# Conditioned, masked linear-attention layer with layer norms and residual output

A Trainium2 kernel in raw Bass, and a series of changes to it. Each change is traced through the code, then its result is given.

The kernel handles the rows in `G` groups of 512, and `steps` runs a software pipeline in which iteration `i` normalizes group `i + 1` (`N`), projects group `i` (`F`), computes attention for group `i - 1` (`B`) and finishes group `i - 2` (`O`). PE does every projection, transpose and attention product into eight PSUM banks (`bt`, `be`, `bk_`, `bv_`); Vector and Scalar evacuate the results and, with Pool, transform them, and SP loads and stores `x_all`. Both softmaxes subtract a maximum, and their sums come from a column of ones in `v_s`. Projections in float32r use high and low halves of each operand. All order between engines, and reuse of every buffer and bank, rests on counting semaphores whose awaited counts, within the pipeline, grow with the group number.

## The inputs

The reference program's inputs, by name, type and shape:

~~~text
x: float32 [128, 64, 256]
cond_2048: float32 [128, 512]
mask_BxSx1_fk1: float32 [128, 64, 1]
L0_cond_ln_w: float32 [256]
L0_cond_ln_b: float32 [256]
L0_cond_Wq: float32 [256, 256]
L0_cond_bq: float32 [256]
L0_cond_Wk: float32 [256, 256]
L0_cond_bk: float32 [256]
L0_cond_Wv: float32 [256, 256]
L0_cond_bv: float32 [256]
L0_cond_W_emb: float32 [512, 512]
L0_cond_b_emb: float32 [512]
L0_cond_ln2_w: float32 [256]
L0_cond_ln2_b: float32 [256]
L0_cond_W_out: float32 [256, 256]
L0_cond_b_out: float32 [256]
~~~

## The kernel

This version passes the check below.

~~~python
import numpy as np
import concourse.bass as bass
from concourse import mybir
from contextlib import ExitStack
def build_layer(nc, x, cond_t, mask_cols, mask_rows, ln_w, ln_b, wq, bq, wk, bk, wv, bv, w_emb, b_emb,
                ln2_w, ln2_b, w_out, b_out, out):
    fp32 = mybir.dt.float32
    f32r = mybir.dt.float32r
    ALU = mybir.AluOpType
    ACT = mybir.ActivationFunctionType
    AX = mybir.AxisListType
    P = 128
    ROWS, D = x.shape
    BATCH, SEQ = mask_rows.shape
    HEADS = 8
    DH = D // HEADS
    C = D // P
    HC = HEADS // C
    GT = 512
    G = ROWS // GT
    T = GT // P
    GB = GT // SEQ
    E = cond_t.shape[0]
    EC = E // P
    AW = DH + 1
    EPS = 1e-5
    ctx = ExitStack()
    with ctx:
        def sb(name, shape, dt=fp32):
            return ctx.enter_context(nc.sbuf_tensor(name, shape, dt))
        def sem(name):
            return ctx.enter_context(nc.semaphore(name))
        x_all = sb("x_all", [P, G, T * D])
        w_qv_hi = sb("w_qv_hi", [P, C, 2 * D], f32r)
        w_qv_lo = sb("w_qv_lo", [P, C, 2 * D], f32r)
        w_k_hi = sb("w_k_hi", [P, C, D], f32r)
        w_k_lo = sb("w_k_lo", [P, C, D], f32r)
        w_o_hi = sb("w_o_hi", [P, C, D], f32r)
        w_o_lo = sb("w_o_lo", [P, C, D], f32r)
        bo_all = sb("bo_all", [P, D])
        ident = sb("ident", [P, P])
        mod_scale = sb("mod_scale", [P, C, BATCH])
        mod_shift = sb("mod_shift", [P, C, BATCH])
        mask_c = sb("mask_c", [P, ROWS // P])
        n_row = sb("n_row", [2, ROWS], f32r)
        ones2 = sb("ones2", [2, P], f32r)
        neg_half = sb("neg_half", [P, T])
        emb = sb("emb", [P, 2 * C, BATCH])
        lnw = sb("lnw", [P, C])
        lnb = sb("lnb", [P, C])
        ln2w = sb("ln2w", [P, C])
        ln2b = sb("ln2b", [P, C])
        b_e = sb("b_e", [P, 2 * C])
        brow = sb("brow", [1, 3 * D])
        fold = sb("fold", [P, C, P])
        inv_row = sb("inv_row", [1, P])
        mask_r = sb("mask_r", [P, SEQ])
        n_hi = sb("n_hi", [P, SEQ], f32r)
        n_lo = sb("n_lo", [P, SEQ], f32r)
        xstat = sb("xstat", [P, T, 6])
        xmv = sb("xmv", [P, T, 2])
        xr = sb("xr", [P, 4, T])
        xhat = sb("xhat", [P, 2, T, D])
        xt_hi = sb("xt_hi", [P, C, GT], f32r)
        xt_lo = sb("xt_lo", [P, C, GT], f32r)
        kmax = sb("kmax", [P, C, GB])
        k_t = sb("k_t", [P, 2, C, GT])
        qmax = sb("qmax", [P, T, HEADS])
        q_s = sb("q_s", [P, 2, T, D])
        v_s = sb("v_s", [P, 2, T, HEADS, AW])
        e_k = sb("e_k", [P, T, D])
        kv = sb("kv", [P, GB, C, HC * AW])
        rk = sb("rk", [P, 2, GB // 2, C])
        q_t = sb("q_t", [P, C, GT])
        rq = sb("rq", [P, T, HEADS])
        y_s = sb("y_s", [P, T, D])
        ystat = sb("ystat", [P, T, 6])
        ymv = sb("ymv", [P, T, 2])
        yr = sb("yr", [P, 4, T])
        z_s = sb("z_s", [P, C, GT])
        th = sb("th", [P, C, GT])
        h_s = sb("h_s", [P, C, GT])
        h_hi = sb("h_hi", [P, C, GT], f32r)
        h_lo = sb("h_lo", [P, C, GT], f32r)
        w_qv = q_t
        w_o = y_s[:, 0:C, :]
        w_k = y_s[:, C:2 * C, :]
        w_e = k_t[:, :, :, :].rearrange("p a c n -> p (a c) n")
        cond = th[:, 0, :].rearrange("p (c b) -> p c b", c=EC)
        tanh_c = th[:, 1, :].rearrange("p (c b) -> p c b", c=EC)
        def bank(name):
            return ctx.enter_context(nc.psum_tensor(name, [P, 512], fp32))
        bt = [bank("bt0"), bank("bt1")]
        be = [bank("be0"), bank("be1")]
        bk_ = [bank("bk0"), bank("bk1")]
        bv_ = [bank("bv0"), bank("bv1")]
        bqv = bv_ + bk_
        w_in = sem("w_in")
        m_in = sem("m_in")
        c_in = sem("c_in")
        n_rows_in = sem("n_rows_in")
        x_in = [sem("x_in0"), sem("x_in1")]
        stored = sem("stored")
        pool_init = sem("pool_init")
        id_zero = sem("id_zero")
        fold_ready = sem("fold_ready")
        beta_done = sem("beta_done")
        tanh_c_ready = sem("tanh_c_ready")
        silu_c_ready = sem("silu_c_ready")
        emb_done = sem("emb_done")
        n_ready = sem("n_ready")
        setup_v = sem("setup_v")
        weights_ready = sem("weights_ready")
        mod_ready = sem("mod_ready")
        xstat_d = sem("xstat_d")
        xmv_d = sem("xmv_d")
        xr_d = sem("xr_d")
        xhat_d = sem("xhat_d")
        xt_d = sem("xt_d")
        hi_d = sem("hi_d")
        lo_d = sem("lo_d")
        k_d = sem("k_d")
        kmax_d = sem("kmax_d")
        ksub_d = sem("ksub_d")
        kexp_d = sem("kexp_d")
        qv_d = sem("qv_d")
        v_d = sem("v_d")
        qmax_d = sem("qmax_d")
        qsub_d = sem("qsub_d")
        qexp_d = sem("qexp_d")
        ekt_d = sem("ekt_d")
        ek_d = sem("ek_d")
        att_d = sem("att_d")
        rk_d = sem("rk_d")
        kv_d = sem("kv_d")
        eqt_d = sem("eqt_d")
        qt_d = sem("qt_d")
        y_d = sem("y_d")
        rq_d = sem("rq_d")
        ys_d = sem("ys_d")
        ystat_d = sem("ystat_d")
        ymv_d = sem("ymv_d")
        yr_d = sem("yr_d")
        yhat_d = sem("yhat_d")
        yhat_a_d = sem("yhat_a_d")
        yt_d = sem("yt_d")
        zs_d = sem("zs_d")
        z_d = sem("z_d")
        th_d = sem("th_d")
        h_d = sem("h_d")
        hhi_d = sem("hhi_d")
        hlo_d = sem("hlo_d")
        xb_d = sem("xb_d")
        o_d = sem("o_d")
        res_d = sem("res_d")
        block = ctx.enter_context(nc.Block())
        def wait(eng, s, n):
            if isinstance(n, int) and n <= 0:
                return
            eng.wait_ge(s, n)
        def wait_apart(eng, s, n):
            wait(eng, s, n)
            if not isinstance(n, int):
                eng.nop(nofuse=True)
        def steps(eng, body):
            def at(i):
                body(i, i % 2, i + 1 < G, 0 <= i < G, 0 <= i - 1 < G, 0 <= i - 2 < G)
            for i in (-1, 0, 1, 2):
                at(i)
            with eng.Fori(1, G // 2 - 1) as turn:
                body(2 * turn + 1, 1, True, True, True, True)
                body(2 * turn + 2, 0, True, True, True, True)
            for i in range(G - 1, G + 2):
                at(i)
        x_h = x.rearrange("(g t p) d -> g p t d", t=T, p=P)
        o_h = out.rearrange("(g t p) d -> g p t d", t=T, p=P)
        def group_of(tensor, g):
            return tensor[:, g:g + 1, :] if isinstance(g, int) else tensor[:, bass.ds(g, 1), :]
        def span(g, n):
            return slice(g * n, g * n + n) if isinstance(g, int) else bass.ds(g * n, n)
        @block.sync
        def _(sp):
            def load_x(g, parity):
                sp.dma_start(group_of(x_all, g).rearrange("p g (t d) -> p (g t) d", t=T),
                             x_h[span(g, 1)].rearrange("g p t d -> p (g t) d")).then_inc(x_in[parity], 16)
            load_x(0, 0)
            sp.dma_start(w_qv[:, :, 0:D], wq.rearrange("(c p) n -> p c n", p=P)).then_inc(w_in, 16)
            sp.dma_start(w_qv[:, :, D:2 * D], wv.rearrange("(c p) n -> p c n", p=P)).then_inc(w_in, 16)
            sp.dma_start(w_k, wk.rearrange("(c p) n -> p c n", p=P)).then_inc(w_in, 16)
            load_x(1, 1)
            sp.dma_start(w_o, w_out.rearrange("(c p) n -> p c n", p=P)).then_inc(w_in, 16)
            sp.dma_start(bo_all[:, :], b_out[None, :].broadcast_to([P, D])).then_inc(w_in, 16)
            def store(g):
                wait(sp, res_d, 2 * g + 2)
                sp.dma_start(o_h[span(g, 1)].rearrange("g p t d -> p (g t) d"),
                             group_of(x_all, g).rearrange("p g (t d) -> p (g t) d", t=T)).then_inc(stored, 16)
            def body(i, par, N, F, B, O):
                if N and not (isinstance(i, int) and i < 1):
                    wait(sp, xstat_d, 4 * i)
                    load_x(i + 1, 1 - par)
                if O and not (isinstance(i, int) and i < 3):
                    store(i - 3)
            steps(sp, body)
            store(G - 1)
            sp.wait_ge(stored, 16 * G)
        @block.gpsimd
        def _(pool):
            for dst, src in ((lnw, ln_w), (lnb, ln_b), (ln2w, ln2_w), (ln2b, ln2_b), (b_e, b_emb)):
                pool.dma_start(dst[:, :], src).then_inc(m_in, 16)
            pool.dma_start(brow[:, 0:D], bq[None, :]).then_inc(m_in, 16)
            pool.dma_start(brow[:, D:2 * D], bv[None, :]).then_inc(m_in, 16)
            pool.dma_start(brow[:, 2 * D:3 * D], bk[None, :]).then_inc(m_in, 16)
            pool.dma_start(mask_c[:, :], mask_cols).then_inc(m_in, 16)
            pool.dma_start(mask_r[:, :], mask_rows).then_inc(m_in, 16)
            pool.memset(ident[:, :], 0.0).then_inc(id_zero, 1)
            pool.memset(neg_half[:, :], -0.5).then_inc(pool_init, 1)
            pool.wait_ge(id_zero, 1)
            pool.affine_select(out=ident[:, :], in_=ident[:, :], compare_op=ALU.not_equal, fill=1.0, base=0,
                               pattern=[[-1, P]], channel_multiplier=1).then_inc(pool_init, 1)
            pool.memset(inv_row[:, :], 1.0 / D).then_inc(pool_init, 1)
            pool.memset(ones2[:, :].bitcast(fp32), 1.0).then_inc(pool_init, 1)
            pool.memset(v_s[:, :, :, :, DH:AW], 1.0).then_inc(pool_init, 1)
            pool.memset(kv[:, :, :, :], 0.0).then_inc(pool_init, 1)
            def body(i, par, N, F, B, O):
                if O:
                    g = i - 2
                    if isinstance(g, int) and g == 0:
                        pool.wait_ge(mod_ready, C)
                    for c in range(C):
                        wait(pool, zs_d, 2 * g + c + 1)
                        nc.gpsimd.tensor_tensor(
                            z_s[:, c, :].rearrange("p (b s) -> p b s", s=SEQ),
                            z_s[:, c, :].rearrange("p (b s) -> p b s", s=SEQ),
                            mod_shift[:, c, span(g, GB)].unsqueeze(2).broadcast_to([P, GB, SEQ]),
                            ALU.add).then_inc(z_d, 1)
                if N:
                    g = i + 1
                    if isinstance(g, int) and g == 0:
                        pool.wait_ge(pool_init, 1)
                    wait(pool, xhat_d, 4 * g)
                    wait_apart(pool, xmv_d, 4 * g + 4)
                    nc.gpsimd.tensor_scalar(xr[:, 0, :], xmv[:, :, 1], 1.0, EPS, ALU.mult, ALU.add).then_inc(xr_d, 1)
                    wait(pool, xr_d, 4 * g + 1)
                    nc.gpsimd.tensor_tensor(xr[:, 1, :], xr[:, 0, :], neg_half[:, :], ALU.pow).then_inc(xr_d, 1)
                    wait(pool, xr_d, 4 * g + 2)
                    nc.gpsimd.tensor_tensor(xr[:, 2, :], xmv[:, :, 0], xr[:, 1, :], ALU.mult).then_inc(xr_d, 1)
                    wait_apart(pool, xr_d, 4 * g + 3)
                    nc.gpsimd.tensor_scalar(xr[:, 3, :], xr[:, 2, :], -1.0, 1.0, ALU.mult, ALU.add).then_inc(xr_d, 1)
                if F:
                    g = i
                    if isinstance(g, int) and g == 0:
                        pool.wait_ge(w_in, 80)
                    wait(pool, xhat_d, 4 * g + 4)
                    xg = group_of(x_all, g).rearrange("p g (t d) -> p (g t) d", t=T)
                    nc.gpsimd.tensor_tensor(xg, xg, bo_all[:, :].unsqueeze(1).broadcast_to([P, T, D]),
                                            ALU.add).then_inc(xb_d, 1)
                if O:
                    g = i - 2
                    for c in range(C):
                        wait(pool, hhi_d, 2 * g + c + 1)
                        wait(pool, o_d, 2 * g)
                        nc.gpsimd.tensor_tensor(h_lo[:, c, :], h_s[:, c, :], h_hi[:, c, :].bitcast(fp32),
                                                ALU.subtract).then_inc(hlo_d, 1)
                if B:
                    g = i - 1
                    wait(pool, yhat_d, 2 * g)
                    wait(pool, yhat_a_d, 2 * g)
                    wait_apart(pool, ymv_d, 4 * g + 4)
                    nc.gpsimd.tensor_scalar(yr[:, 0, :], ymv[:, :, 1], 1.0, EPS, ALU.mult, ALU.add).then_inc(yr_d, 1)
                    wait(pool, yr_d, 4 * g + 1)
                    nc.gpsimd.tensor_tensor(yr[:, 1, :], yr[:, 0, :], neg_half[:, :], ALU.pow).then_inc(yr_d, 1)
                    wait(pool, yr_d, 4 * g + 2)
                    nc.gpsimd.tensor_tensor(yr[:, 2, :], ymv[:, :, 0], yr[:, 1, :], ALU.mult).then_inc(yr_d, 1)
                    wait_apart(pool, yr_d, 4 * g + 3)
                    nc.gpsimd.tensor_scalar(yr[:, 3, :], yr[:, 2, :], -1.0, 0.0, ALU.mult, ALU.add).then_inc(yr_d, 1)
                    wait_apart(pool, yr_d, 4 * g + 4)
                    for t in (0, 1):
                        nc.gpsimd.tensor_scalar(y_s[:, t, :], y_s[:, t, :], yr[:, 1, t:t + 1], yr[:, 3, t:t + 1],
                                                ALU.mult, ALU.add).then_inc(yhat_d, 1)
            steps(pool, body)
        @block.scalar
        def _(act):
            act.dma_start(cond[:, :, :], cond_t.rearrange("(c p) b -> p c b", p=P)).then_inc(c_in, 16)
            act.dma_start(w_e[:, :, :], w_emb.rearrange("(c p) n -> p c n", p=P)).then_inc(c_in, 16)
            act.wait_ge(c_in, 32)
            nc.scalar.activation(tanh_c[:, :, :], cond[:, :, :], ACT.Tanh, scale=0.5).then_inc(tanh_c_ready, 1)
            act.wait_ge(n_ready, 2)
            act.dma_start(n_row[0:1, :].bitcast(fp32).rearrange("o (b s) -> o b s", s=SEQ),
                          n_hi[:, :].bitcast(fp32)).then_inc(n_rows_in, 16)
            act.dma_start(n_row[1:2, :].bitcast(fp32).rearrange("o (b s) -> o b s", s=SEQ),
                          n_lo[:, :].bitcast(fp32)).then_inc(n_rows_in, 16)
            def v_tile(i, par, t):
                wait(act, qv_d, 4 * i + t + 1)
                if t == 0:
                    wait(act, att_d, i - 1)
                nc.scalar.activation(v_s[:, par, t, :, 0:DH],
                                     bqv[t][:, D:2 * D].rearrange("p (h d) -> p h d", d=DH), ACT.Copy,
                                     scale=mask_c[:, i * T + t:i * T + t + 1] if isinstance(i, int)
                                     else mask_c[:, bass.ds(i * T + t, 1)]).then_inc(v_d, 1)
            def kv_blocks(g, e):
                wait(act, rk_d, 2 * g + e + 1)
                if e == 0:
                    wait(act, y_d, 4 * g)
                for h in range(HC):
                    rows = slice(h * DH, h * DH + DH)
                    nc.scalar.activation(
                        kv[rows, e:GB:2, :, h * AW:h * AW + AW],
                        be[e][rows, 0:GB // 2 * C * AW].rearrange("p (b c n) -> p b c n", c=C, n=AW),
                        ACT.Copy).then_inc(kv_d, 1)
            def body(i, par, N, F, B, O):
                if F:
                    for c in range(C):
                        wait(act, xt_d, 2 * i + c + 1)
                        wait(act, qv_d, 4 * i)
                        nc.scalar.activation(xt_hi[:, c, :], bt[c][:, :], ACT.Copy).then_inc(hi_d, 1)
                if B:
                    g = i - 1
                    for e in range(2):
                        wait(act, ekt_d, 2 * g + e + 1)
                        wait(act, att_d, g)
                        nc.scalar.activation(e_k[:, 2 * e:2 * e + 2, :].rearrange("p t d -> p (t d)"), be[e][:, :],
                                             ACT.Copy).then_inc(ek_d, 1)
                if O:
                    g = i - 2
                    for c in range(C):
                        wait(act, z_d, 2 * g + c + 1)
                        wait(act, h_d, 2 * g)
                        nc.scalar.activation(th[:, c, :], z_s[:, c, :], ACT.Tanh, scale=0.5).then_inc(th_d, 1)
                if F:
                    for c in range(C):
                        wait(act, ksub_d, 2 * i + c + 1)
                        nc.scalar.activation(k_t[:, par, c, :], k_t[:, par, c, :], ACT.Exp).then_inc(kexp_d, 1)
                if B:
                    kv_blocks(i - 1, 0)
                    kv_blocks(i - 1, 1)
                if F:
                    v_tile(i, par, 0)
                    v_tile(i, par, 1)
                if O:
                    g = i - 2
                    for c in range(C):
                        wait(act, h_d, 2 * g + c + 1)
                        wait(act, o_d, 2 * g)
                        nc.scalar.activation(h_hi[:, c, :], h_s[:, c, :], ACT.Copy).then_inc(hhi_d, 1)
                if N:
                    g = i + 1
                    wait(act, xr_d, 4 * g + 4)
                    wait(act, xt_d, 2 * g - 2)
                    for t in range(T):
                        nc.scalar.activation(xhat[:, 1 - par, t, :],
                                             group_of(x_all, g)[:, :, t * D:t * D + D].rearrange("p g n -> p (g n)"),
                                             ACT.Identity, scale=xr[:, 1, t:t + 1],
                                             bias=xr[:, 3, t:t + 1]).then_inc(xhat_d, 1)
                if F:
                    v_tile(i, par, 2)
                    v_tile(i, par, 3)
                if B:
                    g = i - 1
                    wait(act, yr_d, 4 * g + 4)
                    for t in (2, 3):
                        nc.scalar.activation(y_s[:, t, :], y_s[:, t, :], ACT.Identity, scale=yr[:, 1, t:t + 1],
                                             bias=yr[:, 3, t:t + 1]).then_inc(yhat_a_d, 1)
                if F:
                    for e in range(2):
                        wait(act, qsub_d, 4 * i + 2 * e + 2)
                        q2 = q_s[:, par, 2 * e:2 * e + 2, :].rearrange("p t d -> p (t d)")
                        nc.scalar.activation(q2, q2, ACT.Exp).then_inc(qexp_d, 1)
            act.wait_ge(m_in, 160)
            steps(act, body)
        @block.vector
        def _(dve):
            done = [0]
            def link(ins):
                done[0] += 1
                ins.then_inc(setup_v, 1)
                dve.wait_ge(setup_v, done[0])
            def x_stats(g, parity):
                first = isinstance(g, int)
                wait(dve, x_in[parity], 16 * (g // 2 + 1) if first else 8 * (g - parity) + 16)
                wait(dve, xr_d, 4 * g)
                for t in range(T):
                    nc.vector.bn_stats(xstat[:, t, :], group_of(x_all, g)[:, :, t * D:t * D + D]
                                       .rearrange("p g n -> p (g n)")).then_inc(xstat_d, 1)
                for t in range(T):
                    wait_apart(dve, xstat_d, 4 * g + t + 1)
                    nc.vector.bn_aggr(xmv[:, t, :], xstat[:, t, :]).then_inc(xmv_d, 1)
            def setup():
                dve.wait_ge(m_in, 160)
                dve.wait_ge(pool_init, 6)
                link(nc.vector.tensor_tensor(lnb[:, :], lnb[:, :], lnw[:, :], ALU.subtract))
                link(nc.vector.memset(fold[:, :, :], 1.0))
                for c in range(C):
                    nc.vector.tensor_scalar(fold[:, c, :], fold[:, c, :], lnb[:, c:c + 1], 1.0 / D,
                                            ALU.mult, ALU.mult).then_inc(fold_ready, 1)
                link(nc.vector.tensor_scalar(mask_r[:, :], mask_r[:, :], -1.0, 1.0, ALU.mult, ALU.add))
                link(nc.vector.tensor_scalar(mask_r[:, :], mask_r[:, :], -1000000.0, None, ALU.mult))
                nc.vector.tensor_copy(n_hi[:, :], mask_r[:, :]).then_inc(n_ready, 1)
                dve.wait_ge(n_ready, 1)
                nc.vector.tensor_tensor(n_lo[:, :], mask_r[:, :], n_hi[:, :].bitcast(fp32),
                                        ALU.subtract).then_inc(n_ready, 1)
                dve.wait_ge(w_in, 80)
                dve.wait_ge(beta_done, 1)
                for c in range(C):
                    link(nc.vector.scalar_tensor_tensor(w_qv[:, c, :], w_qv[:, c, :], lnw[:, c:c + 1], bv_[0][:, :],
                                                        ALU.mult, ALU.add))
                    link(nc.vector.scalar_tensor_tensor(w_k[:, c, :], w_k[:, c, :], lnw[:, c:c + 1],
                                                        bk_[0][:, 0:D], ALU.mult, ALU.add))
                link(nc.vector.tensor_scalar(w_o, w_o, 0.5, None, ALU.mult))
                for w, hi, lo in ((w_qv[:, :, :], w_qv_hi, w_qv_lo), (w_k, w_k_hi, w_k_lo), (w_o, w_o_hi, w_o_lo)):
                    link(nc.vector.tensor_copy(hi[:, :, :], w))
                    nc.vector.tensor_tensor(lo[:, :, :], w, hi[:, :, :].bitcast(fp32),
                                            ALU.subtract).then_inc(weights_ready, 1)
                dve.wait_ge(tanh_c_ready, 1)
                nc.vector.scalar_tensor_tensor(tanh_c[:, :, :], tanh_c[:, :, :], 1.0, cond[:, :, :],
                                               ALU.add, ALU.mult).then_inc(silu_c_ready, 1)
                dve.wait_ge(emb_done, 1)
                for j in range(2 * C):
                    last = nc.vector.tensor_scalar(emb[:, j, :], bk_[1][:, j * BATCH:(j + 1) * BATCH], 0.5,
                                                   b_e[:, j:j + 1], ALU.mult, ALU.add)
                link(last)
                link(nc.vector.tensor_scalar(emb[:, 0:C, :], emb[:, 0:C, :], 1.0, None, ALU.add))
                for c in range(C):
                    nc.vector.tensor_scalar(mod_scale[:, c, :], emb[:, c, :], ln2w[:, c:c + 1], None,
                                            ALU.mult)
                    nc.vector.scalar_tensor_tensor(mod_shift[:, c, :], emb[:, c, :], ln2b[:, c:c + 1],
                                                   emb[:, C + c, :], ALU.mult, ALU.add).then_inc(mod_ready, 1)
            def q_tiles(i, par, tiles):
                q = [b[:, 0:D].rearrange("p (h d) -> p h d", d=DH) for b in bqv]
                for t in tiles:
                    wait(dve, v_d, 4 * i + t + 1)
                    wait(dve, qsub_d, 4 * i + t - 3)
                    nc.vector.tensor_reduce(out=qmax[:, t, :], in_=q[t], axis=AX.X, op=ALU.max).then_inc(qmax_d, 1)
                for t in tiles:
                    if t == 0:
                        wait(dve, eqt_d, 2 * i - 2)
                    wait(dve, qmax_d, 4 * i + t + 1)
                    nc.vector.tensor_tensor(q_s[:, par, t, :].rearrange("p (h d) -> p h d", d=DH), q[t],
                                            qmax[:, t, :].unsqueeze(2).broadcast_to([P, HEADS, DH]),
                                            ALU.subtract).then_inc(qsub_d, 1)
            def body(i, par, N, F, B, O):
                if O:
                    g = i - 2
                    for c in range(C):
                        wait(dve, yt_d, 2 * g + c + 1)
                        wait(dve, h_d, 2 * g)
                        nc.vector.tensor_tensor(
                            z_s[:, c, :].rearrange("p (b s) -> p b s", s=SEQ),
                            be[c][:, :].rearrange("p (b s) -> p b s", s=SEQ),
                            mod_scale[:, c, span(g, GB)].unsqueeze(2).broadcast_to([P, GB, SEQ]),
                            ALU.mult).then_inc(zs_d, 1)
                if F:
                    for c in range(C):
                        wait(dve, hi_d, 2 * i + c + 1)
                        nc.vector.tensor_tensor(xt_lo[:, c, :], bt[c][:, :], xt_hi[:, c, :].bitcast(fp32),
                                                ALU.subtract).then_inc(lo_d, 1)
                if N:
                    x_stats(i + 1, 1 - par)
                if F:
                    for c in range(C):
                        wait(dve, k_d, 2 * i + c + 1)
                        wait(dve, ksub_d, 2 * i + c - 1)
                        kk = bk_[c][:, :].rearrange("p (b s) -> p b s", s=SEQ)
                        nc.vector.tensor_reduce(out=kmax[:, c, :], in_=kk, axis=AX.X, op=ALU.max).then_inc(kmax_d, 1)
                        wait(dve, kmax_d, 2 * i + c + 1)
                        if c == 0:
                            wait(dve, ekt_d, 2 * i - 2)
                        nc.vector.tensor_tensor(k_t[:, par, c, :].rearrange("p (b s) -> p b s", s=SEQ), kk,
                                                kmax[:, c, :].unsqueeze(2).broadcast_to([P, GB, SEQ]),
                                                ALU.subtract).then_inc(ksub_d, 1)
                if O:
                    g = i - 2
                    for c in range(C):
                        wait(dve, th_d, 2 * g + c + 1)
                        wait(dve, hlo_d, 2 * g)
                        nc.vector.scalar_tensor_tensor(h_s[:, c, :], th[:, c, :], 1.0, z_s[:, c, :],
                                                       ALU.add, ALU.mult).then_inc(h_d, 1)
                if B:
                    g = i - 1
                    wait(dve, att_d, g + 1)
                    wait(dve, qt_d, 2 * g)
                    for e in range(2):
                        sums = be[e][:, 0:GB // 2 * C * AW].rearrange("p (b c n) -> p b c n", c=C, n=AW)
                        nc.vector.reciprocal(rk[:, e, :, :], sums[:, :, :, DH]).then_inc(rk_d, 1)
                if B:
                    g = i - 1
                    wait(dve, rk_d, 2 * g + 2)
                    wait(dve, y_d, 4 * g)
                    for c in range(C):
                        wait(dve, eqt_d, 2 * g + c + 1)
                        nc.vector.tensor_tensor(
                            q_t[:, c, :].rearrange("p (b e s) -> p b e s", e=2, s=SEQ),
                            bt[c][:, :].rearrange("p (b e s) -> p b e s", e=2, s=SEQ),
                            rk[:, :, :, c].rearrange("p e b -> p b e").unsqueeze(3)
                            .broadcast_to([P, GB // 2, 2, SEQ]), ALU.mult).then_inc(qt_d, 1)
                if F:
                    q_tiles(i, par, (0, 1))
                if B:
                    g = i - 1
                    y_of = [b[:, 0:C * HC * AW].rearrange("p (h n) -> p h n", n=AW) for b in be + bt]
                    def y_norm(t):
                        wait(dve, rq_d, 4 * g + t + 1)
                        nc.vector.tensor_tensor(y_s[:, t, :].rearrange("p (h d) -> p h d", d=DH),
                                                y_of[t][:, :, 0:DH],
                                                rq[:, t, :].unsqueeze(2).broadcast_to([P, HEADS, DH]),
                                                ALU.mult).then_inc(ys_d, 1)
                    def y_stat(t):
                        wait(dve, ys_d, 4 * g + t + 1)
                        nc.vector.bn_stats(ystat[:, t, :], y_s[:, t, :]).then_inc(ystat_d, 1)
                    wait(dve, yt_d, 2 * g)
                    wait(dve, ys_d, 4 * g)
                    wait(dve, yr_d, 4 * g)
                    for t in range(T):
                        wait(dve, y_d, 4 * g + t + 1)
                        nc.vector.reciprocal(rq[:, t, :], y_of[t][:, :, DH]).then_inc(rq_d, 1)
                        if t > 1:
                            y_stat(t - 2)
                        if t > 0:
                            y_norm(t - 1)
                    y_stat(T - 2)
                    y_norm(T - 1)
                    y_stat(T - 1)
                    for t in range(T):
                        wait_apart(dve, ystat_d, 4 * g + t + 1)
                        nc.vector.bn_aggr(ymv[:, t, :], ystat[:, t, :]).then_inc(ymv_d, 1)
                if F:
                    q_tiles(i, par, (2, 3))
                if O:
                    g = i - 2
                    wait(dve, xb_d, g + 1)
                    for e in range(2):
                        wait(dve, o_d, 2 * g + e + 1)
                        xg = group_of(x_all, g)[:, :, 2 * e * D:2 * e * D + 2 * D].rearrange("p g n -> p (g n)")
                        nc.vector.tensor_tensor(xg, bv_[e][:, :], xg, ALU.add).then_inc(res_d, 1)
            setup()
            steps(dve, body)
        @block.tensor
        def _(pe):
            def mm(dst, lhsT, rhs, start, stop):
                return nc.tensor.matmul(dst, lhsT, rhs, start=start, stop=stop)
            pe.wait_ge(w_in, 80)
            pe.wait_ge(fold_ready, C)
            for dst, w, b0, n in ((bv_[0], w_qv, 0, 2 * D), (bk_[0], w_k, 2 * D, D)):
                for c in range(C):
                    mm(dst[:, 0:n], fold[:, c, :], w[:, c, :], c == 0, False)
                last = mm(dst[:, 0:n], inv_row[:, :], brow[:, b0:b0 + n], False, True)
            last.then_inc(beta_done, 1)
            pe.wait_ge(silu_c_ready, 1)
            pe.wait_ge(c_in, 32)
            for j in range(2 * C):
                for c in range(EC):
                    last = mm(bk_[1][:, j * BATCH:(j + 1) * BATCH], w_e[:, c, j * P:(j + 1) * P], tanh_c[:, c, :],
                              c == 0, c == EC - 1)
            last.then_inc(emb_done, 1)
            def qv_tile(i, t):
                if t < 2:
                    wait(pe, qsub_d, 4 * i + t - 3)
                    wait(pe, res_d, 2 * (i - 3) + t + 1)
                else:
                    wait(pe, ksub_d, 2 * i + t - 1)
                tok = slice(t * P, t * P + P)
                parts = [(xt_hi, w_qv_hi), (xt_hi, w_qv_lo), (xt_lo, w_qv_hi)]
                for n, (a, w) in enumerate(parts):
                    for c in range(C):
                        last = mm(bqv[t][:, :], a[:, c, tok], w[:, c, :], n + c == 0,
                                  n == len(parts) - 1 and c == C - 1)
                last.then_inc(qv_d, 1)
            def body(i, par, N, F, B, O):
                if F:
                    for c in range(C):
                        if c == 0:
                            wait(pe, xhat_d, 4 * i + 4)
                        wait(pe, ys_d, 4 * (i - 2) + c + 3)
                        for t in range(T):
                            last = nc.tensor.transpose(bt[c][:, t * P:t * P + P], xhat[:, par, t, c * P:c * P + P],
                                                       ident[:, :])
                        last.then_inc(xt_d, 1)
                if B:
                    g = i - 1
                    wait(pe, kexp_d, 2 * g + 2)
                    for e in range(2):
                        wait(pe, zs_d, 2 * (g - 1) + e + 1)
                        for t in (2 * e, 2 * e + 1):
                            for c in range(C):
                                last = nc.tensor.transpose(be[e][:, (t % 2) * D + c * P:(t % 2) * D + c * P + P],
                                                           k_t[:, 1 - par, c, t * P:t * P + P], ident[:, :])
                        last.then_inc(ekt_d, 1)
                if F:
                    for c in range(C):
                        out_c = slice(c * P, c * P + P)
                        wait_apart(pe, qsub_d, 4 * i + c - 1)
                        mm(bk_[c][:, :], ones2[:, :], n_row[:, span(i, GT)], True, False)
                        wait(pe, hi_d, 2 * i + 2)
                        for j in range(C):
                            mm(bk_[c][:, :], w_k_hi[:, j, out_c], xt_hi[:, j, :], False, False)
                            mm(bk_[c][:, :], w_k_lo[:, j, out_c], xt_hi[:, j, :], False, False)
                        wait(pe, lo_d, 2 * i + 2)
                        for j in range(C):
                            last = mm(bk_[c][:, :], w_k_hi[:, j, out_c], xt_lo[:, j, :], False, j == C - 1)
                        last.then_inc(k_d, 1)
                if B:
                    g = i - 1
                    wait(pe, qexp_d, 2 * g + 2)
                    for c in range(C):
                        wait(pe, lo_d, 2 * (g + 1) + c + 1 if F else 2 * G)
                        for t in range(T):
                            last = nc.tensor.transpose(bt[c][:, t * P:t * P + P], q_s[:, 1 - par, t, c * P:c * P + P],
                                                       ident[:, :])
                        last.then_inc(eqt_d, 1)
                if B:
                    g = i - 1
                    wait(pe, ek_d, 2 * g + 2)
                    wait_apart(pe, v_d, 4 * g + 4)
                    for b in range(GB):
                        t, e = b // 2, b % 2
                        rows = slice(e * SEQ, e * SEQ + SEQ)
                        for c in range(C):
                            col = (t * C + c) * AW
                            for h in range(HC):
                                ch = c * P + h * DH
                                last = mm(be[e][h * DH:h * DH + DH, col:col + AW], e_k[rows, t, ch:ch + DH],
                                          v_s[rows, 1 - par, t, c * HC + h, :], True, True)
                    last.then_inc(att_d, 1)
                if F:
                    qv_tile(i, 0)
                    qv_tile(i, 1)
                if B:
                    g = i - 1
                    wait(pe, kv_d, 8 * g + 8)
                    wait(pe, qt_d, 2 * g + 2)
                    for t in range(T):
                        yb = be[t] if t < 2 else bt[t - 2]
                        for c in range(C):
                            for e in range(2):
                                last = mm(yb[e * SEQ:e * SEQ + SEQ, c * HC * AW:(c + 1) * HC * AW],
                                          q_t[:, c, t * P + e * SEQ:t * P + e * SEQ + SEQ], kv[:, 2 * t + e, c, :],
                                          True, True)
                        last.then_inc(y_d, 1)
                if F:
                    qv_tile(i, 2)
                    qv_tile(i, 3)
                if O:
                    g = i - 2
                    wait(pe, hlo_d, 2 * g + 2)
                    parts = [(h_hi, w_o_hi), (h_hi, w_o_lo), (h_lo, w_o_hi)]
                    for e in range(2):
                        wait(pe, qsub_d, 4 * i + e + 1 if F else 4 * G)
                        if not F:
                            wait(pe, res_d, 2 * g + e - 1)
                        for t in (2 * e, 2 * e + 1):
                            for n, (a, w) in enumerate(parts):
                                for c in range(C):
                                    last = mm(bv_[e][:, (t % 2) * D:(t % 2) * D + D], a[:, c, t * P:t * P + P],
                                              w[:, c, :], n + c == 0, n == len(parts) - 1 and c == C - 1)
                        last.then_inc(o_d, 1)
                if B:
                    g = i - 1
                    wait(pe, yhat_d, 2 * g + 2)
                    wait(pe, yhat_a_d, 2 * g + 2)
                    for c in range(C):
                        wait(pe, ys_d, 4 * g + c + 1)
                        for t in range(T):
                            last = nc.tensor.transpose(be[c][:, t * P:t * P + P], y_s[:, t, c * P:c * P + P],
                                                       ident[:, :])
                        last.then_inc(yt_d, 1)
            pe.wait_ge(pool_init, 6)
            pe.wait_ge(n_rows_in, 32)
            pe.wait_ge(weights_ready, 3)
            steps(pe, body)
_ARGS = ["x", "cond_t", "mask_cols", "mask_rows", "ln_w", "ln_b", "wq", "bq", "wk", "bk", "wv", "bv", "w_emb",
         "b_emb", "ln2_w", "ln2_b", "w_out", "b_out"]
def kernel(x, cond_2048, mask_BxSx1_fk1, L0_cond_ln_w, L0_cond_ln_b, L0_cond_Wq, L0_cond_bq, L0_cond_Wk, L0_cond_bk,
           L0_cond_Wv, L0_cond_bv, L0_cond_W_emb, L0_cond_b_emb, L0_cond_ln2_w, L0_cond_ln2_b, L0_cond_W_out,
           L0_cond_b_out):
    import concourse.bacc as _bacc
    from concourse.bass_utils import run_bass_kernel_spmd as _run
    b, s, d = x.shape
    P = 128
    def columns(v):
        return np.ascontiguousarray(np.asarray(v).reshape(-1, P).T)
    mask = np.asarray(mask_BxSx1_fk1)
    arrays = [np.asarray(x).reshape(b * s, d), np.ascontiguousarray(np.asarray(cond_2048).T), columns(mask.reshape(-1)),
              mask.reshape(b, s), columns(L0_cond_ln_w), columns(L0_cond_ln_b), L0_cond_Wq, L0_cond_bq, L0_cond_Wk,
              L0_cond_bk, L0_cond_Wv, L0_cond_bv, L0_cond_W_emb, columns(L0_cond_b_emb), columns(L0_cond_ln2_w),
              columns(L0_cond_ln2_b), L0_cond_W_out, L0_cond_b_out]
    nc = _bacc.Bacc("TRN2", target_bir_lowering=False, num_devices=1)
    feed, args = {}, []
    for name, a in zip(_ARGS, arrays):
        a = np.ascontiguousarray(a)
        feed[f"in_{name}"] = a
        args.append(nc.dram_tensor(f"in_{name}", a.shape, mybir.dt.from_np(a.dtype), kind="ExternalInput").ap())
    out = nc.dram_tensor("out_0", (b * s, d), mybir.dt.float32, kind="ExternalOutput").ap()
    build_layer(nc, *args, out)
    r = _run(nc, [feed], core_ids=[0])
    return r.results[0]["out_0"].reshape(b, s, d)
~~~

## The check

Each version is built for the chip and then run in the instruction-level simulator with its race detector on. The run must end, and the outputs must be finite and agree with the reference within bounds. A version can fail by a data race (a PSUM bank conflict among them), a semaphore race, a deadlock, NaN or inf, wrong values, a read of memory that it has not written, or a refusal by the build. The simulator fills memory that was never written with NaN and refuses most reads of bytes that still belong to an earlier tile.

## Change 1, to the kernel above

~~~diff
--- before.py
+++ after.py
@@ -140,6 +140,7 @@
         ys_d = sem("ys_d")
         ystat_d = sem("ystat_d")
         ymv_d = sem("ymv_d")
+        yve_d = sem("yve_d")
         yr_d = sem("yr_d")
         yhat_d = sem("yhat_d")
         yhat_a_d = sem("yhat_a_d")
@@ -265,15 +266,11 @@
                     g = i - 1
                     wait(pool, yhat_d, 2 * g)
                     wait(pool, yhat_a_d, 2 * g)
-                    wait_apart(pool, ymv_d, 4 * g + 4)
-                    nc.gpsimd.tensor_scalar(yr[:, 0, :], ymv[:, :, 1], 1.0, EPS, ALU.mult, ALU.add).then_inc(yr_d, 1)
-                    wait(pool, yr_d, 4 * g + 1)
+                    wait(pool, yve_d, 2 * g + 2)
                     nc.gpsimd.tensor_tensor(yr[:, 1, :], yr[:, 0, :], neg_half[:, :], ALU.pow).then_inc(yr_d, 1)
-                    wait(pool, yr_d, 4 * g + 2)
-                    nc.gpsimd.tensor_tensor(yr[:, 2, :], ymv[:, :, 0], yr[:, 1, :], ALU.mult).then_inc(yr_d, 1)
-                    wait_apart(pool, yr_d, 4 * g + 3)
-                    nc.gpsimd.tensor_scalar(yr[:, 3, :], yr[:, 2, :], -1.0, 0.0, ALU.mult, ALU.add).then_inc(yr_d, 1)
-                    wait_apart(pool, yr_d, 4 * g + 4)
+                    wait(pool, yr_d, 2 * g + 1)
+                    nc.gpsimd.tensor_tensor(yr[:, 3, :], yr[:, 2, :], yr[:, 1, :], ALU.mult).then_inc(yr_d, 1)
+                    wait_apart(pool, yr_d, 2 * g + 2)
                     for t in (0, 1):
                         nc.gpsimd.tensor_scalar(y_s[:, t, :], y_s[:, t, :], yr[:, 1, t:t + 1], yr[:, 3, t:t + 1],
                                                 ALU.mult, ALU.add).then_inc(yhat_d, 1)
@@ -356,7 +353,7 @@
                     v_tile(i, par, 3)
                 if B:
                     g = i - 1
-                    wait(act, yr_d, 4 * g + 4)
+                    wait(act, yr_d, 2 * g + 2)
                     for t in (2, 3):
                         nc.scalar.activation(y_s[:, t, :], y_s[:, t, :], ACT.Identity, scale=yr[:, 1, t:t + 1],
                                              bias=yr[:, 3, t:t + 1]).then_inc(yhat_a_d, 1)
@@ -438,6 +435,11 @@
                                             qmax[:, t, :].unsqueeze(2).broadcast_to([P, HEADS, DH]),
                                             ALU.subtract).then_inc(qsub_d, 1)
             def body(i, par, N, F, B, O):
+                if F:
+                    for c in range(C):
+                        wait(dve, hi_d, 2 * i + c + 1)
+                        nc.vector.tensor_tensor(xt_lo[:, c, :], bt[c][:, :], xt_hi[:, c, :].bitcast(fp32),
+                                                ALU.subtract).then_inc(lo_d, 1)
                 if O:
                     g = i - 2
                     for c in range(C):
@@ -448,11 +450,6 @@
                             be[c][:, :].rearrange("p (b s) -> p b s", s=SEQ),
                             mod_scale[:, c, span(g, GB)].unsqueeze(2).broadcast_to([P, GB, SEQ]),
                             ALU.mult).then_inc(zs_d, 1)
-                if F:
-                    for c in range(C):
-                        wait(dve, hi_d, 2 * i + c + 1)
-                        nc.vector.tensor_tensor(xt_lo[:, c, :], bt[c][:, :], xt_hi[:, c, :].bitcast(fp32),
-                                                ALU.subtract).then_inc(lo_d, 1)
                 if N:
                     x_stats(i + 1, 1 - par)
                 if F:
@@ -467,13 +464,6 @@
                         nc.vector.tensor_tensor(k_t[:, par, c, :].rearrange("p (b s) -> p b s", s=SEQ), kk,
                                                 kmax[:, c, :].unsqueeze(2).broadcast_to([P, GB, SEQ]),
                                                 ALU.subtract).then_inc(ksub_d, 1)
-                if O:
-                    g = i - 2
-                    for c in range(C):
-                        wait(dve, th_d, 2 * g + c + 1)
-                        wait(dve, hlo_d, 2 * g)
-                        nc.vector.scalar_tensor_tensor(h_s[:, c, :], th[:, c, :], 1.0, z_s[:, c, :],
-                                                       ALU.add, ALU.mult).then_inc(h_d, 1)
                 if B:
                     g = i - 1
                     wait(dve, att_d, g + 1)
@@ -492,6 +482,13 @@
                             bt[c][:, :].rearrange("p (b e s) -> p b e s", e=2, s=SEQ),
                             rk[:, :, :, c].rearrange("p e b -> p b e").unsqueeze(3)
                             .broadcast_to([P, GB // 2, 2, SEQ]), ALU.mult).then_inc(qt_d, 1)
+                if O:
+                    g = i - 2
+                    for c in range(C):
+                        wait(dve, th_d, 2 * g + c + 1)
+                        wait(dve, hlo_d, 2 * g)
+                        nc.vector.scalar_tensor_tensor(h_s[:, c, :], th[:, c, :], 1.0, z_s[:, c, :],
+                                                       ALU.add, ALU.mult).then_inc(h_d, 1)
                 if F:
                     q_tiles(i, par, (0, 1))
                 if B:
@@ -508,7 +505,7 @@
                         nc.vector.bn_stats(ystat[:, t, :], y_s[:, t, :]).then_inc(ystat_d, 1)
                     wait(dve, yt_d, 2 * g)
                     wait(dve, ys_d, 4 * g)
-                    wait(dve, yr_d, 4 * g)
+                    wait(dve, yr_d, 2 * g)
                     for t in range(T):
                         wait(dve, y_d, 4 * g + t + 1)
                         nc.vector.reciprocal(rq[:, t, :], y_of[t][:, :, DH]).then_inc(rq_d, 1)
@@ -522,6 +519,10 @@
                     for t in range(T):
                         wait_apart(dve, ystat_d, 4 * g + t + 1)
                         nc.vector.bn_aggr(ymv[:, t, :], ystat[:, t, :]).then_inc(ymv_d, 1)
+                    wait(dve, yhat_a_d, 2 * g)
+                    wait_apart(dve, ymv_d, 4 * g + 4)
+                    nc.vector.tensor_scalar(yr[:, 0, :], ymv[:, :, 1], 1.0, EPS, ALU.mult, ALU.add).then_inc(yve_d, 1)
+                    nc.vector.tensor_scalar(yr[:, 2, :], ymv[:, :, 0], -1.0, None, ALU.mult).then_inc(yve_d, 1)
                 if F:
                     q_tiles(i, par, (2, 3))
                 if O:
@@ -564,6 +565,15 @@
                         last = mm(bqv[t][:, :], a[:, c, tok], w[:, c, :], n + c == 0,
                                   n == len(parts) - 1 and c == C - 1)
                 last.then_inc(qv_d, 1)
+            def exp_k_transposed(g, par):
+                wait(pe, kexp_d, 2 * g + 2)
+                for e in range(2):
+                    wait(pe, zs_d, 2 * (g - 1) + e + 1)
+                    for t in (2 * e, 2 * e + 1):
+                        for c in range(C):
+                            last = nc.tensor.transpose(be[e][:, (t % 2) * D + c * P:(t % 2) * D + c * P + P],
+                                                       k_t[:, 1 - par, c, t * P:t * P + P], ident[:, :])
+                    last.then_inc(ekt_d, 1)
             def body(i, par, N, F, B, O):
                 if F:
                     for c in range(C):
~~~

The change moves the `yr[:, 0, :]` and `yr[:, 2, :]` computations from Pool to Vector behind `yve_d`, halves the `yr_d` counts, reorders Vector's `xt_lo` and `h_s` steps, and defines `exp_k_transposed`. Two things are to be checked: whether every `yr` row is rewritten only after its previous group's readers finish, and whether the reordered Vector steps leave no cycle of waits among the engines.

Vector writes `yr[:, 0, :]` and `yr[:, 2, :]`, adding two to `yve_d` per group. Pool reads row 0 in its `ALU.pow` and row 2 in the `ALU.mult` that follows. Each adds one to `yr_d`, so group `g - 1`'s reads are complete at `2 * g`, which Vector awaits first. Rows 1 and 3 are Pool's, read later by its two `tensor_scalar` steps and Scalar's two activations. Those readers bring `yhat_d` and `yhat_a_d` to `2 * g`, and Pool awaits both before rewriting. Every row is protected.

In iteration `i`, `xt_lo` needs `hi_d`, which follows PE's first step. The `z_s` step needs `yt_d` from the end of PE's iteration `i - 1`; its `zs_d` releases the `k_t` transposes. `h_s` needs `th_d`, reached through `zs_d` and `z_d`. It now stands behind `att_d` and `eqt_d`, which PE raises without this group's `h_d`. Scalar first awaits that count for `h_hi`, after `kv_blocks` and `v_tile` 0 and 1. The `yve_d` writes need `y_d`, which needs no `yr_d` of the same group. `exp_k_transposed` is never called. No circle closes.

Verdict: it passes the check.

Result: the version passed the check.

## Change 2, on top of change 1

~~~diff
--- before.py
+++ after.py
@@ -584,18 +584,18 @@
                             last = nc.tensor.transpose(bt[c][:, t * P:t * P + P], xhat[:, par, t, c * P:c * P + P],
                                                        ident[:, :])
                         last.then_inc(xt_d, 1)
-                if B:
-                    g = i - 1
-                    wait(pe, kexp_d, 2 * g + 2)
-                    for e in range(2):
-                        wait(pe, zs_d, 2 * (g - 1) + e + 1)
-                        for t in (2 * e, 2 * e + 1):
-                            for c in range(C):
-                                last = nc.tensor.transpose(be[e][:, (t % 2) * D + c * P:(t % 2) * D + c * P + P],
-                                                           k_t[:, 1 - par, c, t * P:t * P + P], ident[:, :])
-                        last.then_inc(ekt_d, 1)
-                if F:
-                    for c in range(C):
+                if O:
+                    g = i - 2
+                    wait(pe, yhat_d, 2 * g + 2)
+                    wait(pe, yhat_a_d, 2 * g + 2)
+                    for c in range(C):
+                        wait(pe, ys_d, 4 * g + c + 1)
+                        for t in range(T):
+                            last = nc.tensor.transpose(be[c][:, t * P:t * P + P], y_s[:, t, c * P:c * P + P],
+                                                       ident[:, :])
+                        last.then_inc(yt_d, 1)
+                for c in range(C):
+                    if F:
                         out_c = slice(c * P, c * P + P)
                         wait_apart(pe, qsub_d, 4 * i + c - 1)
                         mm(bk_[c][:, :], ones2[:, :], n_row[:, span(i, GT)], True, False)
@@ -607,6 +607,8 @@
                         for j in range(C):
                             last = mm(bk_[c][:, :], w_k_hi[:, j, out_c], xt_lo[:, j, :], False, j == C - 1)
                         last.then_inc(k_d, 1)
+                    if B and c == 0:
+                        exp_k_transposed(i - 1, par)
                 if B:
                     g = i - 1
                     wait(pe, qexp_d, 2 * g + 2)
@@ -662,16 +664,6 @@
                                     last = mm(bv_[e][:, (t % 2) * D:(t % 2) * D + D], a[:, c, t * P:t * P + P],
                                               w[:, c, :], n + c == 0, n == len(parts) - 1 and c == C - 1)
                         last.then_inc(o_d, 1)
-                if B:
-                    g = i - 1
-                    wait(pe, yhat_d, 2 * g + 2)
-                    wait(pe, yhat_a_d, 2 * g + 2)
-                    for c in range(C):
-                        wait(pe, ys_d, 4 * g + c + 1)
-                        for t in range(T):
-                            last = nc.tensor.transpose(be[c][:, t * P:t * P + P], y_s[:, t, c * P:c * P + P],
-                                                       ident[:, :])
-                        last.then_inc(yt_d, 1)
             pe.wait_ge(pool_init, 6)
             pe.wait_ge(n_rows_in, 32)
             pe.wait_ge(weights_ready, 3)
~~~

The change moves the `y_s` transposes into the next iteration's `O` step, ahead of the K matmuls, and calls `exp_k_transposed` after the first K tile. Two things are to be checked: whether `be` still holds each `y_s` transpose until Vector's `zs_d` read of it completes, and whether every wait on `yt_d`, `k_d` and `ekt_d` can be met in the new PE order.

In iteration `i` the `O` step writes `be[c]` with the `y_s` transposes of group `i - 2`, after `ys_d` shows that `y_norm(c)` has read the bank. K tile 0 then writes `bk_[0]`. The next writer of `be` is `exp_k_transposed(i - 1, par)`, which awaits `zs_d` at `2 * (g - 1) + e + 1`, that is `2 * (i - 2) + e + 1`. Vector raises that count when it has read `be[e]`, so each transpose survives its read.

The new step awaits `yhat_d`, `yhat_a_d` and `ys_d` of group `i - 2`, all raised in iteration `i - 1`. It brings `yt_d` to `2 * i - 2`, which covers both of Vector's waits; iteration `G + 1` serves group `G - 1`. K tile 0 needs `lo_d`, and `xt_lo` comes first on Vector. The `k_t` transposes need `kexp_d` from iteration `i - 1` and `zs_d`, which Vector raises before any `k_d` wait. K tile 1 follows and completes `k_d`. Scalar's `ekt_d` wait comes after its `hi_d` work, and Vector's, `2 * i - 2`, was met in iteration `i - 1`. Every wait is met.

Verdict: it passes the check.

Result: the version passed the check.

## Change 3, to the kernel above

~~~diff
--- before.py
+++ after.py
@@ -508,7 +508,7 @@
                         nc.vector.bn_stats(ystat[:, t, :], y_s[:, t, :]).then_inc(ystat_d, 1)
                     wait(dve, yt_d, 2 * g)
                     wait(dve, ys_d, 4 * g)
-                    wait(dve, yr_d, 4 * g)
+                    wait(dve, yr_d, 2 * g)
                     for t in range(T):
                         wait(dve, y_d, 4 * g + t + 1)
                         nc.vector.reciprocal(rq[:, t, :], y_of[t][:, :, DH]).then_inc(rq_d, 1)
~~~

The change lowers the count that Vector awaits on `yr_d`, before its y normalization of group `g`, from `4 * g` to `2 * g`. Two things are to be checked: whether Pool's reads of `ymv` for the previous group are ordered before `bn_aggr` rewrites it, and whether `y_s` is rewritten only after its Pool, Scalar and PE readers finish.

For group `g - 1`, Pool reads `ymv[:, :, 1]` in the step that takes `yr_d` to `4 * g - 3`, and `ymv[:, :, 0]` in the one that takes it to `4 * g - 1`. The new count does not cover both: for `g` of 1 it is 2 against 3. Two lines above stands `wait(dve, yt_d, 2 * g)`. PE raises `yt_d` to that count only after awaiting `yhat_d` at `2 * g`, and Pool raises `yhat_d` for group `g - 1` only behind its `yr_d` wait for `4 * g`. The chain therefore puts both reads before `bn_aggr`.

`y_norm` rewrites `y_s`. Its earlier readers on other engines are Pool on tiles 0 and 1, Scalar on tiles 2 and 3, and PE's eight transposes. PE awaits `yhat_d` and `yhat_a_d` at `2 * g` before transposing. The TensorE page of the Trainium skill has matmuls, of which these transposes are a mode, complete in program order, so `yt_d` at `2 * g` means that all eight are finished. A smaller count adds no blocked wait.

Verdict: it passes the check.

Result: the version passed the check.

## Change 4, on top of change 2

~~~diff
--- before.py
+++ after.py
@@ -505,7 +505,7 @@
                         nc.vector.bn_stats(ystat[:, t, :], y_s[:, t, :]).then_inc(ystat_d, 1)
                     wait(dve, yt_d, 2 * g)
                     wait(dve, ys_d, 4 * g)
-                    wait(dve, yr_d, 2 * g)
+                    wait(dve, yr_d, 4 * g)
                     for t in range(T):
                         wait(dve, y_d, 4 * g + t + 1)
                         nc.vector.reciprocal(rq[:, t, :], y_of[t][:, :, DH]).then_inc(rq_d, 1)
~~~

The change raises the count that Vector awaits on `yr_d`, before its y normalization of group `g`, from `2 * g` to `4 * g`. Two things are to be checked: whether the rewrites of `yr[:, 0, :]` and `yr[:, 2, :]` follow Pool's reads for the previous group, and whether Pool's increments of `yr_d` available before that wait reach `4 * g` for every group.

Pool reads `yr[:, 0, :]` in its `ALU.pow` and `yr[:, 2, :]` in the following `ALU.mult`, and each adds one to `yr_d`. Group `g - 1`'s reads are complete at `2 * g`. A wait for `4 * g` ahead of Vector's two `tensor_scalar` writes lets neither pass early, so the rewrites are ordered.

Those two steps are the only increments of `yr_d`. Before Vector's wait for group `g`, Pool can finish groups 0 to `g - 1`, which gives `2 * g`. For group 0 the awaited count is 0 and `wait` returns; Vector takes `yve_d` to 2 and Pool takes `yr_d` to 2.

In iteration 2, with `g` equal to 1, Vector awaits `yr_d` at 4. Pool's third increment stands behind `wait(pool, yve_d, 2 * g + 2)`, which needs 4. The two missing `yve_d` increments come after Vector's own wait. Vector and Pool hold each other, Scalar's `yr_d` wait also needs 4, and PE in iteration 3 needs `ys_d` at 7 with 4 present. The run cannot end.

Verdict: it deadlocks.

Result: the version deadlocked.

~~~text
DeadlockException: Deadlock detected!
simulate(): machine quiescent with 21 timeline(s) still parked — deadlock:
  core 0 I-1227: parked on SemWait { wait: SyncWait { sync_type: semaphore, id: 147, ant_name: Some("yr_d"), wait_mode: sem_ge_imm, wait_value: Some(4), wait_reg: None }, receive_overhead_ns: 11 }
  core 0 I-235: parked on SemWait { wait: SyncWait { sync_type: semaphore, id: 146, ant_name: Some("yve_d"), wait_mode: sem_ge_imm, wait_value: Some(4), wait_reg: None }, receive_overhead_ns: 35 }
  core 0 I-237: parked on DeviceAcquire { device: Engine { engine: Pool, component: WAIT_STAGE }, role: OTHER, parts: DeviceParts { mask: 65535, mode: 0 } }
  core 0 I-2384: parked on DeviceAcquire { device: Engine { engine: PE, component: WAIT_STAGE }, role: OTHER, parts: DeviceParts { mask: 65535, mode: 0 } }
[cut]
~~~
